# A change to a kernel

A Trainium2 kernel in Tile for eight cores. Each change is traced through the code before it is run; then its result is given, and at the end why.

## The inputs

From the reference program:

~~~python
kernel_name = 'mk_adaln_d1_jaxref_r8_c58ec4'
~~~

The reference program's inputs, by name, type and shape, before any split over the cores:

~~~text
L0_attn_x: bfloat16 [8, 512, 128]
L0_attn_wq: bfloat16 [1024, 128]
L0_attn_wk: bfloat16 [1024, 128]
L0_attn_wv: bfloat16 [1024, 128]
L0_attn_wo: bfloat16 [128, 1024]
L0_ffn_g_shared: bfloat16 [128]
L0_ffn_W1_s: bfloat16 [2, 128, 512]
L0_ffn_b1_s: bfloat16 [2, 512]
L0_ffn_W2_s: bfloat16 [2, 512, 128]
L0_ffn_b2_s: bfloat16 [2, 128]
L0_ffn_g_routed: bfloat16 [128]
L0_ffn_W1_r: bfloat16 [8, 128, 512]
L0_ffn_b1_r: bfloat16 [8, 512]
L0_ffn_W2_r: bfloat16 [8, 512, 128]
L0_ffn_b2_r: bfloat16 [8, 128]
L0_ffn_centroids: bfloat16 [128, 8]
L0_c: bfloat16 [8, 128]
L0_wmod: bfloat16 [128, 768]
~~~

## The kernel

This version passes the check below.

~~~python
from contextlib import ExitStack
from concourse import mybir, bass
import concourse.tile as tile
from concourse.masks import make_identity
AF = mybir.ActivationFunctionType
ALU = mybir.AluOpType
BF = mybir.dt.bfloat16
F32 = mybir.dt.float32
ET = mybir.EngineType
SHIFT = -40.0
PSUM = bass.MemoryType.PSUM
def input_shard_spec():
    b = ("core_a", "core_b", "hbm")
    return {"L0_attn_x": (b, None, None), "L0_c": (b, None)}
def bc(ap, shape):
    return ap.broadcast_to(shape)
def kernel(tc, ins, outs):
    nc = tc.nc
    out = outs[0]
    V, A, G, T = nc.vector, nc.scalar, nc.gpsimd, nc.tensor
    with ExitStack() as es:
        cp = es.enter_context(tc.tile_pool(name="const", bufs=1))
        wp = es.enter_context(tc.tile_pool(name="work", bufs=2))
        es.enter_context(tc.manual_schedule(engines={ET.PE, ET.Activation, ET.DVE, ET.Pool}))
        xin = ins["L0_attn_x"]
        X0 = cp.tile([128, 128], BF, name="X0")
        X1 = cp.tile([128, 3, 128], BF, name="X1")
        col = cp.tile([128, 3], BF, name="col")
        W3 = [cp.tile([128, 8, 128], BF, name=f"W{i}") for i in range(3)]
        wmA = cp.tile([128, 256], BF, name="wmA")
        wmB = cp.tile([128, 512], BF, name="wmB")
        wo = cp.tile([128, 1024], BF, name="wo")
        b1t = cp.tile([10, 512], BF, name="b1t")
        b2 = cp.tile([10, 128], BF, name="b2")
        cen = cp.tile([128, 8], BF, name="cen")
        W1 = cp.tile([128, 10, 512], BF, name="W1")
        W2 = cp.tile([128, 10, 4, 128], BF, name="W2")
        def xg(g):
            return X0[:] if g == 0 else X1[:, g - 1, :]
        def qkv(i, k):
            return dict(out=W3[i][:], in_=ins[k].rearrange("(b p) c -> p b c" if i == 2 else "(p b) c -> p b c", b=8))
        nc.sync.dma_start(out=X0[:], in_=xin[0].rearrange("(h q p) c -> q h p c", h=2, q=4)[0])
        nc.scalar.dma_start(out=col[:, 0:1], in_=ins["L0_c"].rearrange("a c -> c a"))
        G.dma_start(out=wmA[:], in_=ins["L0_wmod"][:, 0:256])
        nc.sync.dma_start(**qkv(0, "L0_attn_wq"))
        nc.sync.dma_start(**qkv(1, "L0_attn_wk"))
        nc.sync.dma_start(**qkv(2, "L0_attn_wv"))
        for hf in range(2):
            nc.sync.dma_start(out=X1[64 * hf:64 * hf + 64], in_=xin[0, 256 * hf + 64:256 * hf + 256, :].rearrange("(g p) c -> p g c", p=64))
        nc.sync.dma_start(out=wmB[:], in_=ins["L0_wmod"][:, 256:768])
        nc.sync.dma_start(out=wo[:], in_=ins["L0_attn_wo"][:, :])
        nc.sync.dma_start(out=col[:, 1:2], in_=ins["L0_ffn_g_shared"][:].rearrange("(c a) -> c a", a=1))
        nc.sync.dma_start(out=col[:, 2:3], in_=ins["L0_ffn_g_routed"][:].rearrange("(c a) -> c a", a=1))
        nc.sync.dma_start(out=cen[:], in_=ins["L0_ffn_centroids"][:, :])
        nc.sync.dma_start(out=b1t[0:2, :], in_=ins["L0_ffn_b1_s"][:, :])
        nc.sync.dma_start(out=b1t[2:10, :], in_=ins["L0_ffn_b1_r"][:, :])
        nc.sync.dma_start(out=W1[:, 0:2], in_=ins["L0_ffn_W1_s"].rearrange("e c h -> c e h"))
        nc.sync.dma_start(out=W1[:, 2:10], in_=ins["L0_ffn_W1_r"].rearrange("e c h -> c e h"))
        nc.sync.dma_start(out=W2[:, 0:2], in_=ins["L0_ffn_W2_s"].rearrange("e (p k) c -> p e k c", k=4))
        nc.sync.dma_start(out=W2[:, 2:10], in_=ins["L0_ffn_W2_r"].rearrange("e (p k) c -> p e k c", k=4))
        nc.sync.dma_start(out=b2[0:8, :], in_=ins["L0_ffn_b2_r"][:, :])
        nc.sync.dma_start(out=b2[8:10, :], in_=ins["L0_ffn_b2_s"][:, :])
        A.preload_act_table_set("natural_log_exp_and_others")
        warm = cp.tile([128, 512], BF, name="warm")
        V.memset(warm[:], 0.0)
        idf = cp.tile([128, 128], F32, name="idf")
        make_identity(nc, idf[:])
        idb = cp.tile([128, 128], BF, name="idb")
        G.tensor_copy(idb[:], idf[:])
        mhalf = cp.tile([128, 3, 1], F32, name="mhalf")
        G.memset(mhalf[:], -0.5)
        ebase = cp.tile([128, 8], F32, name="ebase")
        G.memset(ebase[:], 2.718281828459045)
        hT, QT, KT, VA, OT = [], [], [], [], []
        for g in range(4):
            hT.append(cp.tile([128, 128], BF, name=f"hT{g}"))
            QT.append(cp.tile([128, 2, 16, 32], BF, name=f"QT{g}"))
            KT.append(cp.tile([128, 2, 16, 32], BF, name=f"KT{g}"))
            VA.append(cp.tile([128, 2, 2, 4, 65], BF, name=f"VA{g}"))
            OT.append(cp.tile([128, 8, 128], BF, name=f"OT{g}"))
            G.memset(VA[g][:, :, :, :, 64:65], 1.0)
        WT = [cp.tile([128, 1024], BF, name=f"WT{i}") for i in range(3)]
        WoT = cp.tile([128, 8, 128], BF, name="WoT")
        mrow = cp.tile([128, 4, 128], F32, name="mrow")
        gbb = cp.tile([128, 128], BF, name="gbb")
        saca = cp.tile([128, 2], F32, name="saca")
        b1T = cp.tile([128, 4, 10], F32, name="b1T")
        cenf = cp.tile([128, 8], F32, name="cenf")
        Rall = cp.tile([128, 8, 2, 4, 1], F32, name="Rall")
        xT = cp.tile([128, 512], BF, name="xT")
        lg = cp.tile([128, 4, 8], F32, name="lg")
        pw = cp.tile([128, 4, 8], F32, name="pw")
        nl = cp.tile([128, 4, 8], F32, name="nl")
        bounce = nc.dram_tensor("bounce", [512, 128], F32)
        base4 = cp.tile([128, 4, 128], F32, name="base4")
        psI = tc.tile_pool(name="psI", bufs=1, space=PSUM)
        pi_ = psI.__enter__()
        bk = [pi_.tile([128, 512], F32, name=f"bk{i}") for i in range(8)]
        def mt(shape, dt, name):
            return pm_.tile(shape, dt, tag="m", name=name)
        def small(name, n=1):
            return wp.tile([128, n], F32, tag=name, name=name)
        def rstd_pool(var, eps, tag):
            e, r = small(tag + "e"), small(tag + "r")
            G.tensor_scalar(e[:], var, eps, None, op0=ALU.add)
            G.tensor_tensor(r[:], e[:], mhalf[:, 0], op=ALU.pow)
            return r
        def rstd_act(var, eps, tag):
            e, r = small(tag + "e"), small(tag + "r")
            A.activation(e[:], var, AF.Ln, bias=eps)
            A.activation(r[:], e[:], AF.Exp, scale=-0.5)
            return r
        def stats(x, mv):
            st = small("bs6", 6)
            V.bn_stats(st[:], x)
            V.bn_aggr(mv, st[:])
        def ln1_t(g, xn):
            pt = mt([128, 128], BF, "pt")
            T.transpose(pt[:], xn[:], idb[:])
            return pt
        def ln1_b(g, pt):
            V.tensor_scalar(hT[g][:], pt[:], saca[:, 1:2], saca[:, 0:1], op0=ALU.mult, op1=ALU.add)
        def wtr(i, pa, pb):
            for b in range(8):
                T.transpose((pa if b < 5 else pb)[:, 128 * (b % 5):128 * (b % 5) + 128], W3[i][:, b, :], idb[:])
        def wev(i, pa, pb):
            for cp_, p, lo, n in ((V.tensor_copy, pa, 0, 5), (A.copy, pb, 5, 3)):
                cp_(WT[i][:].rearrange("h (c b q) -> h b c q", b=8, c=16)[:, lo:lo + n], p[:, 0:128 * n].rearrange("h (b c q) -> h b c q", b=n, c=16))
        def qkm(g, i, half, pq):
            for c in range(8):
                pos = 4 * (c % 2) + c // 2
                for hf in range(2):
                    T.matmul(pq[64 * hf:64 * hf + 64, 64 * pos:64 * pos + 64], lhsT=WT[i][:, 64 * (8 * half + c):64 * (8 * half + c) + 64],
                             rhs=hT[g][:, 64 * hf:64 * hf + 64], start=True, stop=True)
        def qkc(g, i, half, pq, copy, pp=slice(0, 2), lo=0, hi=8):
            copy((QT, KT)[i][g][:, pp, 8 * half + lo:8 * half + hi, :], pq[:].rearrange("p (c q t) -> p q c t", c=8, q=2)[:, pp, lo:hi, :])
        def qk(g, i, half, copy):
            pq = mt([128, 512], F32, "pq")
            qkm(g, i, half, pq)
            qkc(g, i, half, pq, copy)
        def vproj(g, hf, copy):
            wv = WT[2][:].rearrange("p (i j r) -> p i j r", i=2, j=4)
            pv = mt([128, 512], F32, "pv")
            for pp in range(2):
                for j in range(4):
                    T.matmul(pv[32 * j:32 * j + 32, 256 * pp:256 * pp + 256], lhsT=hT[g][:, 64 * hf + 32 * pp:64 * hf + 32 * pp + 32],
                             rhs=wv[:, :, j, :], start=True, stop=True, tile_position=(0, 32 * j))
            copy(VA[g][:, hf, :, :, 0:64], pv[:].rearrange("p (a b d) -> p a b d", a=2, b=4))
        VS = {}
        def vfull(g, hf, copy):
            if hf == 0:
                VS[g] = wp.tile([128, 16, 65], BF, tag="VS", name="VS")
                G.memset(VS[g][:, :, 64:65], 1.0)
            if hf < 2:
                pv = mt([128, 512], F32, "pv")
                T.matmul(pv[:], lhsT=hT[g][:], rhs=WT[2][:, 512 * hf:512 * hf + 512], start=True, stop=True)
                copy(VS[g][:].rearrange("p (j k) d -> p j k d", j=4)[:, :, 2 * hf:2 * hf + 2, 0:64], pv[:].rearrange("p (j r d) -> p j r d", j=4, r=2))
            if hf == 2:
                vb = nc.dram_tensor(f"vb{g}", [128, 1040], BF)
                nc.sync.dma_start(out=vb[:, :], in_=VS[g][:].rearrange("p c d -> p (c d)"))
                for h in range(4):
                    nc.sync.dma_start(out=VA[g][:, h // 2, h % 2, :, :].rearrange("p k d -> p (k d)"),
                                      in_=vb[32 * h:32 * h + 32, :].rearrange("t (j x) -> j t x", j=4))
        St, Pt, Ot = {}, {}, {}
        def S_(n):
            q, jb = n // 4, n % 4
            g, pp = q // 2, q % 2
            S = St[n] = ps_.tile([128, 2, 512], F32, tag="s", name="S")
            for hd in range(2):
                T.matmul(S[:, hd, :], lhsT=KT[g][64 * hd:64 * hd + 64, pp, 4 * jb:4 * jb + 4, :],
                         rhs=QT[g][64 * hd:64 * hd + 64, pp, :, :], start=True, stop=True)
        def E_(n):
            P = Pt[n] = wp.tile([128, 2, 512], BF, tag="P", name="P", bufs=6)
            A.activation(P[:], St.pop(n)[:], AF.Exp, scale=0.125, bias=SHIFT)
        def AV_(n):
            q, jb = n // 4, n % 4
            g, pp = q // 2, q % 2
            if jb == 0:
                Ot[q] = po_.tile([128, 2, 512], F32, tag="o", name="O")
            P = Pt.pop(n)
            O = Ot[q][:, :, 0:260].rearrange("p h (b d) -> p h b d", b=4)
            if n > 23 and jb < 3:
                T.matmul(Ot[q][:, 0, 260:512], lhsT=idb[:], rhs=warm[:, 0:252], start=(jb == 0), stop=False, skip_group_check=True)
            for hd in range(2):
                for ib in range(4):
                    T.matmul(O[:, hd, ib, :], lhsT=P[:, hd, 128 * ib:128 * ib + 128], rhs=VA[g][:, hd, pp, jb, :],
                             start=(jb == 0 and ib == 0 and not (n > 23 and hd == 0)), stop=(jb == 3 and ib == 3), skip_group_check=True)
            if jb == 3:
                norm(q)
        Ons = {}
        def norm(q):
            O = Ot.pop(q)[:, :, 0:260].rearrange("p h (b d) -> p h b d", b=4)
            V.reciprocal(Rall[:, q], O[:, :, :, 64:65])
            On = Ons[q] = wp.tile([128, 2, 4, 64], BF, tag="On", name="On", bufs=4)
            V.tensor_mul(On[:], O[:, :, :, 0:64], bc(Rall[:, q], [128, 2, 4, 64]))
        def otr(q):
            g, pp = q // 2, q % 2
            pT = mt([128, 2, 2, 128], BF, "pT")
            for hd in range(2):
                for i2 in range(2):
                    T.transpose(pT[:, hd, i2, :], Ons[q][:, hd, 2 * i2:2 * i2 + 2, :], idb[:])
            dst = OT[g][:].rearrange("p k (h q t) -> p h k q t", h=2, q=2)[:, :, :, pp, :]
            V.tensor_copy(dst, pT[:].rearrange("p h i (c t) -> p h (i c) t", c=4))
        st = [dict() for _ in range(4)]
        def post1(g):
            py = st[g]["py"] = mt([128, 128], F32, "py")
            T.matmul(py[:], lhsT=idb[:], rhs=xg(g), start=True, stop=False)
            for k in range(8):
                T.matmul(py[:], lhsT=OT[g][:, k, :], rhs=WoT[:, k, :], start=False, stop=(k == 7))
        def post2(g):
            py = st[g]["py"]
            mv = small("mv", 2)
            stats(py[:], mv[:])
            x1 = st[g]["x1"] = wp.tile([128, 128], F32, tag="x1", name="x1")
            V.tensor_copy(x1[:], py[:])
            r = rstd_pool(mv[:, 1:2], 1e-5, "b")
            u = st[g]["u"] = wp.tile([128, 128], F32, tag="u", name="u")
            G.tensor_scalar(u[:], x1[:], mv[:, 0:1], r[:], op0=ALU.subtract, op1=ALU.mult)
            G.tensor_mul(u[:], u[:], mrow[:, 2, :])
            G.tensor_add(u[:], u[:], mrow[:, 1, :])
        def msq(u, eps=0.0):
            junk = wp.tile([128, 128], F32, tag="junk", name="junk")
            ms = small("ms")
            V.tensor_tensor_reduce(junk[:], u[:], u[:], 1.0 / 128, eps, op0=ALU.mult, op1=ALU.add, accum_out=ms[:])
            return ms
        def post3(g):
            u = st[g]["u"]
            r2 = rstd_pool(msq(u)[:], 1.1920929e-07, "c")
            ur = st[g]["ur"] = wp.tile([128, 128], BF, tag="ur", name="ur")
            G.tensor_scalar(ur[:], u[:], r2[:], None, op0=ALU.mult)
        def post4(g, copy=V.tensor_copy):
            pt = mt([128, 128], BF, "ptu")
            T.transpose(pt[:], st[g]["ur"][:], idb[:])
            copy(xT[:].rearrange("c (h q t) -> c h q t", h=2, q=4)[:, :, g, :], pt[:].rearrange("c (h t) -> c h t", h=2))
        def post5(g):
            u, x1 = st[g]["u"], st[g]["x1"]
            pu = mt([128, 128], F32, "pu")
            T.transpose(pu[:], u[:], idf[:])
            uT = st[g]["uT"] = wp.tile([128, 128], F32, tag="uT", name="uT")
            V.tensor_copy(uT[:], pu[:])
            if g < 3:
                base(g)
        def base(g):
            u, x1 = st[g]["u"], st[g]["x1"]
            bs = wp.tile([128, 128], F32, tag="bs", name="bs")
            G.tensor_mul(bs[:], u[:], mrow[:, 3, :])
            G.tensor_add(bs[:], bs[:], x1[:])
            for hf in range(2):
                nc.sync.dma_start(out=bounce[256 * hf + 64 * g:256 * hf + 64 * g + 64, :], in_=bs[64 * hf:64 * hf + 64, :])
        def post6(g):
            pl = mt([128, 8], F32, "pl")
            T.matmul(pl[:], lhsT=st[g]["uT"][:], rhs=cenf[:], start=True, stop=True)
            V.tensor_copy(lg[:, g, :], pl[:])
            V.tensor_scalar(nl[:, g, :], lg[:, g, :], -1.0, 87.0, op0=ALU.mult, op1=ALU.min)
            if g == 1:
                later.append(lambda: A.activation(pw[:, 0:2, :], nl[:, 0:2, :], AF.Exp))
        def pwr(g):
            G.tensor_tensor(pw[:, g, :], ebase[:], nl[:, g, :], op=ALU.pow)
        def chain1(g):
            py = st[g]["py"]
            mv = small("mv", 2)
            stats(py[:], mv[:])
            r = rstd_pool(mv[:, 1:2], 1e-5, "b")
            tt = wp.tile([128, 128], F32, tag="tt", name="tt")
            V.scalar_tensor_tensor(tt[:], in0=py[:], scalar=mv[:, 0:1], in1=mrow[:, 2, :], op0=ALU.subtract, op1=ALU.mult)
            x1 = st[g]["x1"] = wp.tile([128, 128], F32, tag="x1", name="x1")
            V.tensor_copy(x1[:], py[:])
            st[g]["tt"], st[g]["r"] = tt, r
        def chain2(g):
            u = st[g]["u"] = wp.tile([128, 128], F32, tag="u", name="u")
            V.scalar_tensor_tensor(u[:], in0=st[g]["tt"][:], scalar=st[g]["r"][:], in1=mrow[:, 1, :], op0=ALU.mult, op1=ALU.add)
            r2 = st[g]["r2"] = small("cr")
            G.tensor_tensor(r2[:], msq(u, 1.1920929e-07)[:], mhalf[:, 0], op=ALU.pow)
        def chain3(g):
            ur = st[g]["ur"] = wp.tile([128, 128], BF, tag="ur", name="ur")
            V.tensor_scalar(ur[:], st[g]["u"][:], st[g]["r2"][:], None, op0=ALU.mult)
        def warmup(k, n=512):
            for _ in range(k):
                T.matmul(bk[7][:, 0:n], lhsT=warm[:, 0:128], rhs=warm[:, 0:n], start=True, stop=True)
        warmup(7)
        mv0 = cp.tile([128, 2], F32, name="mv0")
        stats(X0[:], mv0[:])
        r0 = rstd_act(mv0[:, 1:2], 1e-5, "a")
        cf = small("cf")
        sl = small("sl")
        shl = cp.tile([128, 2], BF, name="shl")
        V.tensor_scalar(cf[:], col[:, 0:1], -87.0, None, op0=ALU.max)
        A.activation(sl[:], cf[:], AF.Exp, scale=-1.0)
        xn0 = wp.tile([128, 128], BF, tag="xn0", name="xn0")
        V.tensor_scalar(xn0[:], X0[:], mv0[:, 0:1], r0[:], op0=ALU.subtract, op1=ALU.mult)
        V.tensor_scalar(sl[:], sl[:], 1.0, None, op0=ALU.add)
        V.reciprocal(sl[:], sl[:])
        V.tensor_scalar(cf[:], col[:, 0:1], 1.0, None, op0=ALU.mult)
        V.tensor_scalar(shl[:, 0:1], sl[:], cf[:], None, op0=ALU.mult)
        V.scalar_tensor_tensor(shl[:, 1:2], in0=sl[:], scalar=cf[:], in1=shl[:, 0:1], op0=ALU.mult, op1=ALU.subtract)
        pt0 = bk[0][:].bitcast(BF)
        T.transpose(pt0[:, 0:128], xn0[:], idb[:])
        pm = bk[1]
        pwb = [bk[i][:].bitcast(BF) for i in range(2, 6)]
        wtr(0, pwb[0], pwb[1])
        warmup(2)
        for k in range(2):
            for q in range(2):
                T.matmul(pm[:, k:k + 1], lhsT=wmA[:, 128 * k:128 * k + 128], rhs=shl[:, q:q + 1], start=(q == 0), stop=(q == 1))
        wev(0, pwb[0], pwb[1])
        V.tensor_copy(saca[:, 0:1], pm[:, 0:1])
        V.tensor_scalar(saca[:, 1:2], pm[:, 1:2], 1.0, None, op0=ALU.add)
        V.tensor_scalar(hT[0][:], pt0[:, 0:128], saca[:, 1:2], saca[:, 0:1], op0=ALU.mult, op1=ALU.add)
        wtr(1, pwb[2], pwb[3])
        qkm(0, 0, 0, bk[6])
        qkm(0, 0, 1, bk[7])
        wev(1, pwb[2], pwb[3])
        qkc(0, 0, 0, bk[6], V.tensor_copy, slice(0, 1))
        qkc(0, 0, 1, bk[7], A.copy, slice(0, 1))
        qkm(0, 1, 0, bk[0])
        qkm(0, 1, 1, bk[1])
        qkc(0, 1, 0, bk[0], V.tensor_copy, slice(0, 1))
        qkc(0, 0, 1, bk[7], A.copy, slice(1, 2))
        qkc(0, 0, 0, bk[6], A.copy, slice(1, 2))
        qkc(0, 1, 1, bk[1], V.tensor_copy, slice(0, 1))
        qkc(0, 1, 0, bk[0], V.tensor_copy, slice(1, 2))
        qkc(0, 1, 1, bk[1], V.tensor_copy, slice(1, 2))
        psI.__exit__(None, None, None)
        pm_ = es.enter_context(tc.tile_pool(name="psM", bufs=2, space=PSUM, reuse_waits="tile"))
        psO = tc.tile_pool(name="psO", bufs=1, space=PSUM, reuse_waits="tile", side="right")
        po_ = psO.__enter__()
        psS = tc.tile_pool(name="psS", bufs=2, space=PSUM, reuse_waits="tile")
        ps_ = psS.__enter__()
        def wvt():
            p2 = mt([128, 1024], BF, "pw2")
            for b in range(8):
                T.transpose(p2[:, 128 * b:128 * b + 128], W3[2][:, b, :], idb[:])
            V.tensor_copy(WT[2][:], p2[:])
        S_(0)
        E_(0)
        S_(1)
        bg = {n: [] for n in range(33)}
        mvs = cp.tile([128, 3, 2], F32, name="mvs")
        r13 = cp.tile([128, 3, 1], F32, name="r13")
        xns = [cp.tile([128, 128], BF, name=f"xn{g}") for g in range(1, 4)]
        def ln1_next(gs, E):
            for g in gs:
                stats(X1[:, g, :], mvs[:, g, :])
            r = r13[:, gs[0]:gs[-1] + 1]
            G.tensor_scalar(r, mvs[:, gs[0]:gs[-1] + 1, 1:2], 1e-5, None, op0=ALU.add)
            G.tensor_tensor(r, r, mhalf[:, 0:len(gs)], op=ALU.pow)
            return lambda: [E.tensor_scalar(xns[g][:], X1[:, g, :], mvs[:, g, 0:1], r13[:, g], op0=ALU.subtract, op1=ALU.mult) for g in gs]
        def late_const():
            prow = mt([128, 512], F32, "prow")
            for q in range(2):
                T.matmul(prow[:], lhsT=bc(shl[:, q:q + 1], [128, 128]), rhs=wmB[:], start=(q == 0), stop=(q == 1))
            return prow
        def late_sign():
            for k in (0, 3):
                m = mrow[:, k, :]
                ge = wp.tile([128, 128], F32, tag="ge", name="ge")
                lt = wp.tile([128, 128], F32, tag="lt", name="lt")
                hi = wp.tile([128, 128], F32, tag="hi", name="hi")
                lo = wp.tile([128, 128], F32, tag="lo", name="lo")
                G.tensor_scalar(ge[:], m, 0.0, None, op0=ALU.is_ge)
                G.tensor_scalar(lt[:], m, 0.0, None, op0=ALU.is_lt)
                G.tensor_scalar(hi[:], m, 0.25, None, op0=ALU.max)
                G.tensor_scalar(lo[:], m, -0.25, None, op0=ALU.min)
                G.tensor_mul(ge[:], ge[:], hi[:])
                G.tensor_mul(lt[:], lt[:], lo[:])
                G.tensor_add(m, ge[:], lt[:])
            G.tensor_scalar(mrow[:, 2, :], mrow[:, 2, :], 1.0, None, op0=ALU.add)
            G.tensor_copy(gbb[:], mrow[:, 3, :])
        def late_b1():
            p = mt([128, 4, 10], BF, "pb1")
            for k in range(4):
                T.transpose(p[:, k, :], b1t[:].rearrange("e (p k) -> e k p", k=4)[:, k, :], idb[0:10, 0:10])
            V.tensor_copy(b1T[:], p[:])
            G.tensor_copy(cenf[:], cen[:])
        def w1s(e0, e1):
            V.tensor_scalar(W1[:, e0:e1], W1[:, e0:e1], col[:, 1 + (e0 >= 2):2 + (e0 >= 2)], None, op0=ALU.mult)
        def w2s(e):
            V.tensor_mul(W2[:, e], W2[:, e], bc(gbb[:].rearrange("p (a c) -> p a c", a=1), [128, 4, 128]))
        def w2p(e):
            G.tensor_mul(W2[:, e], W2[:, e], bc(gbb[:].rearrange("p (a c) -> p a c", a=1), [128, 4, 128]))
        def b2s():
            G.tensor_mul(b2[:], b2[:], gbb[0:10, :])
        def add(n, f, *a):
            bg[n].append(lambda: f(*a))
        def hTn(g):
            ln1_b(g, ln1_t(g, xns[g - 1]))
        def ga_wo(h):
            p = mt([128, 512], BF, "pwo")
            for k in range(4):
                T.transpose(p[:, 128 * k:128 * k + 128], wo[:, 512 * h + 128 * k:512 * h + 128 * k + 128], idb[:])
            V.tensor_mul(WoT[:, 4 * h:4 * h + 4], p[:].rearrange("p (k c) -> p k c", k=4), bc(mrow[:, 0:1, :], [128, 4, 128]))
        C = V.tensor_copy
        later = []
        def D(dst, src):
            later.append(lambda: A.copy(dst, src))
        ctx = {}
        add(0, lambda: ctx.__setitem__("x1", ln1_next([0], V)))
        add(0, wvt)
        add(1, vproj, 0, 0, D)
        add(1, lambda: ctx["x1"]())
        add(2, vproj, 0, 1, C)
        add(2, hTn, 1)
        add(3, lambda: D(mrow[:], late_const()[:].rearrange("p (k c) -> p k c", k=4)))
        add(3, lambda: ln1_next([1, 2], G)())
        add(4, qk, 1, 0, 0, C)
        add(4, qk, 1, 0, 1, D)
        add(5, late_sign)
        add(5, qk, 1, 1, 0, C)
        add(6, qk, 1, 1, 1, C)
        add(7, vproj, 1, 0, D)
        add(8, hTn, 2)
        add(8, vproj, 1, 1, C)
        add(13, ga_wo, 0)
        add(15, ga_wo, 1)
        add(13, late_b1)
        add(14, hTn, 3)
        add(18, w1s, 0, 1)
        add(19, w1s, 2, 3)
        add(22, w1s, 3, 4)
        for g in (1, 2):
            b = 8 * g
            add(b + (g == 1), vfull, g + 1, 0, D)
            add(b + 1, vfull, g + 1, 1, C)
            add(b + 3, vfull, g + 1, 2, None)
            add(b + 3, qk, g + 1, 0, 0, C)
            add(b + 4, qk, g + 1, 0, 1, D)
            bg[b + 5].insert(0, lambda g=g: qk(g + 1, 1, 0, C))
            add(b + 7, qk, g + 1, 1, 1, C)
        for q in range(7):
            bg[4 * q + 6 - (q == 5) + (q == 6)].insert(0, lambda q=q: otr(q))
        for g, t in enumerate(((17, 18, 20, 21, 23, 24), (24, 25, 26, 27, 28, None), (26, 27, 28, 29, None, None))):
            add(t[0], post1, g)
            bg[t[1]].insert(0, lambda g=g: chain1(g))
            add(t[2], chain2, g)
            add(t[3], chain3, g)
            if t[4]:
                bg[t[4]].insert(0, lambda g=g: (post4(g), post5(g)))
            if t[5]:
                add(t[5], post6, g)
        add(19, b2s)
        add(15, w2p, 0)
        add(16, w2p, 2)
        add(19, w2p, 3)
        add(22, w2p, 4)
        add(25, w1s, 4, 5)
        avs = {3: [0], 4: [1, 2], 5: [3], 6: [4, 5]}
        for q in range(2, 8):
            avs[4 * q + 1] = []
            avs[4 * q + 2] = [4 * q, 4 * q + 1]
        avs[30], avs[31] = [28, 29, 30], []
        for n in range(7, 32):
            avs.setdefault(n, [n - 1])
        for n in range(32):
            if n + 1 < 32 and n > 0:
                S_(n + 1)
            if n > 0:
                E_(n)
            for f in later:
                f()
            later.clear()
            if n == 30:
                post6(1)
            for k in avs.get(n, []):
                AV_(k)
            for f in bg[n]:
                f()
        psS.__exit__(None, None, None)
        psH = es.enter_context(tc.tile_pool(name="psH", bufs=4, space=PSUM, reuse_waits="tile"))
        acc = cp.tile([128, 4, 128], F32, name="acc")
        G4 = cp.tile([128, 4, 10], F32, name="G4")
        gT = cp.tile([10, 512], F32, name="gT")
        gTb = cp.tile([10, 512], BF, name="gTb")
        GTs, Ys = {}, {}
        ORD = [0, 2, 3, 4, 5, 6, 7, 8, 9, 1]
        def up(i, lo=0, hi=256, rep=1):
            e, hb = ORD[i // 4], i % 4
            if i not in GTs:
                GTs[i] = wp.tile([128, 512], BF, tag="gl", name="gl", bufs=18)
            n = hi - lo
            H = psH.tile([128, 2, n], F32, tag="h", name="H")
            for _ in range(rep):
                T.matmul(H[:], lhsT=W1[:, e, :].rearrange("c (p k) -> c k p", k=4)[:, hb, :],
                         rhs=xT[:].rearrange("c (h t) -> c h t", h=2)[:, :, lo:hi], start=True, stop=True)
            A.activation(GTs[i][:].rearrange("p (h t) -> p h t", h=2)[:, :, lo:hi], H[:], AF.Gelu, bias=b1T[:, hb, e:e + 1])
        def down(i):
            k, hb = i // 4, i % 4
            e = ORD[k]
            if hb == 0:
                Ys[k] = psY.tile([128, 4, 128], F32, tag="y", name="Y")
            for t in range(4):
                T.matmul(Ys[k][:, t, :], lhsT=GTs[i][:].rearrange("h (p t) -> h t p", t=4)[:, t, :], rhs=W2[:, e, hb, :],
                         start=(hb == 0 and t == 0), stop=(hb == 3 and t == 3), skip_group_check=True)
        def router():
            sc = wp.tile([128, 4, 8], F32, tag="sc", name="sc")
            m8 = wp.tile([128, 4, 8], F32, tag="m8", name="m8")
            mk = wp.tile([128, 4, 8], F32, tag="mk", name="mk")
            sm = wp.tile([128, 4, 1], F32, tag="sm", name="sm")
            gt = wp.tile([128, 4, 10], F32, tag="gt", name="gt")
            V.memset(gt[:, :, 8:10], 1.0)
            for g in range(4):
                V.max(m8[:, g, :], lg[:, g, :])
            V.tensor_tensor(mk[:], lg[:], bc(m8[:, :, 1:2], [128, 4, 8]), op=ALU.is_ge)
            V.tensor_scalar(sc[:], pw[:], 1.0, None, op0=ALU.add)
            V.reciprocal(sc[:], sc[:])
            V.reduce_sum(sm[:], sc[:], axis=mybir.AxisListType.X)
            V.tensor_mul(mk[:], mk[:], sc[:])
            V.reciprocal(sm[:], sm[:])
            V.tensor_mul(gt[:, :, 0:8], mk[:], bc(sm[:], [128, 4, 8]))
            return gt
        def router1(gt):
            pg = mt([10, 4, 128], F32, "pg")
            for g in range(4):
                T.transpose(pg[:, g, :], gt[:, g, :], idf[:])
            V.tensor_copy(gT[:].rearrange("e (h q t) -> e q h t", h=2, q=4), pg[:].rearrange("e q (h t) -> e q h t", h=2))
            G.tensor_copy(gTb[:], gT[:])
        def router2():
            p4 = mt([128, 4, 10], F32, "p4")
            for t in range(4):
                T.transpose(p4[:, t, :], gT[:].rearrange("e (p t) -> e t p", t=4)[:, t, :], idf[0:10, 0:10])
            V.tensor_copy(G4[:], p4[:])
        def bias2():
            pb = mt([128, 4, 128], F32, "pb")
            for t in range(4):
                T.matmul(pb[:, t, :], lhsT=gTb[:].rearrange("e (p t) -> e t p", t=4)[:, t, :], rhs=b2[:], start=True, stop=True)
            V.tensor_add(acc[:], acc[:], pb[:])
        def combine(k):
            e = ORD[k]
            for t in range(4):
                V.scalar_tensor_tensor(acc[:, t, :], in0=Ys[k][:, t, :], scalar=G4[:, t, e - 2:e - 1], in1=acc[:, t, :], op0=ALU.mult, op1=ALU.add)
        ones = cp.tile([128, 1], BF, name="ones")
        G.memset(ones[:], 1.0)
        okh = cp.tile([128, 64], BF, name="okh")
        okl = cp.tile([128, 64], BF, name="okl")
        cnt = cp.tile([1, 1], F32, name="cnt")
        flag = cp.tile([1, 1], mybir.dt.int32, name="flag")
        def guard0():
            R = Rall[:].rearrange("p q h b a -> p (q h b a)")
            G.tensor_scalar(okh[:], R, 1e25, None, op0=ALU.is_le)
            G.tensor_scalar(okl[:], R, 1e-30, None, op0=ALU.is_ge)
            G.tensor_mul(okh[:], okh[:], okl[:])
        def guard1():
            pk = guard["pk"] = mt([1, 64], F32, "pk")
            T.matmul(pk[:], lhsT=ones[:], rhs=okh[:], start=True, stop=True)
        def guard2():
            V.reduce_sum(cnt[:], guard["pk"][:], axis=mybir.AxisListType.X)
            V.tensor_scalar(flag[:], cnt[:], 8191.5, None, op0=ALU.is_lt)
        guard = {}
        NE = 12
        AV_(31)
        post4(2, A.copy)
        for i in range(4):
            up(i, 0, 192)
        otr(7)
        post5(2)
        up(4, 0, 192)
        post1(3)
        chain1(3)
        w1s(5, 6)
        post6(2)
        for i in range(5, NE):
            up(i, 0, 192, 1 if i < NE - 1 else 5)
        chain2(3)
        w1s(6, 7)
        chain3(3)
        post4(3)
        post5(3)
        pwr(2)
        post6(3)
        pwr(3)
        base(3)
        psO.__exit__(None, None, None)
        psY = es.enter_context(tc.tile_pool(name="psY", bufs=2, space=PSUM, side="right", reuse_waits="tile"))
        L = 4
        for i in range(NE):
            up(i, 192, 256)
            if i >= L:
                down(i - L)
            if i == 8:
                V.tensor_copy(acc[:], Ys[0][:])
                nc.sync.dma_start(out=base4[:], in_=bounce[:, :].rearrange("(p t) c -> p t c", t=4))
        gt = router()
        guard0()
        for i in range(NE, 40 + L):
            if i < 40:
                up(i)
            down(i - L)
            k = (i - L) // 4
            if (i - L) % 4 == 1:
                if k + 2 < 10:
                    w2s(ORD[k + 2])
                if k + 4 < 10:
                    w1s(ORD[k + 4], ORD[k + 4] + 1)
            if i == NE + 1:
                router1(gt)
            if i == 20:
                guard1()
            if i == 24:
                guard2()
            if i == NE + 3:
                router2()
                combine(1)
            if i == NE + 6:
                bias2()
            if (i - L) % 4 == 3:
                if 1 < k < 9:
                    combine(k)
                if k == 5:
                    V.tensor_add(acc[:], acc[:], base4[:])
        OB = [cp.tile([128, 2, 128], BF, name=f"OB{h}") for h in range(2)]
        def final():
            for h in range(2):
                V.tensor_add(OB[h][:], Ys[9][:, 2 * h:2 * h + 2, :], acc[:, 2 * h:2 * h + 2, :])
        final()
        def exact_pair(q):
            g, pp = q // 2, q % 2
            On = Ons[q] = wp.tile([128, 2, 4, 64], BF, tag="On", name="On", bufs=4)
            for hd in range(2):
                for ib in range(4):
                    hs = slice(64 * hd, 64 * hd + 64)
                    S = psH.tile([128, 512], F32, tag="h", name="Sx")
                    T.matmul(S[:], lhsT=QT[g][hs, pp, 4 * ib:4 * ib + 4, :], rhs=KT[g][hs, pp, :, :], start=True, stop=True)
                    mx, ls = small("mx"), small("ls")
                    V.reduce_max(mx[:], S[:], axis=mybir.AxisListType.X)
                    V.tensor_scalar(mx[:], mx[:], -0.125, None, op0=ALU.mult)
                    P = wp.tile([128, 512], BF, tag="Px", name="Px")
                    A.activation(P[:], S[:], AF.Exp, scale=0.125, bias=mx[:], accum_out=ls[:])
                    V.reciprocal(ls[:], ls[:])
                    pT = mt([128, 4, 128], BF, "pPT")
                    for jb in range(4):
                        T.transpose(pT[:, jb, :], P[:, 128 * jb:128 * jb + 128], idb[:])
                    PT = wp.tile([128, 4, 128], BF, tag="PTx", name="PTx")
                    V.tensor_copy(PT[:], pT[:])
                    O = psY.tile([128, 64], F32, tag="y", name="Ox")
                    for jb in range(4):
                        T.matmul(O[:], lhsT=PT[:, jb, :], rhs=VA[g][:, hd, pp, jb, 0:64], start=(jb == 0), stop=(jb == 3))
                    V.tensor_scalar(On[:, hd, ib, :], O[:], ls[:], None, op0=ALU.mult)
            otr(q)
        def exact():
            for g in range(4):
                exact_pair(2 * g)
                exact_pair(2 * g + 1)
                post1(g)
                chain1(g)
                chain2(g)
                chain3(g)
                post4(g)
                post5(g)
                post6(g)
                if g > 1:
                    pwr(g)
                if g == 3:
                    base(g)
            for f in later:
                f()
            later.clear()
            nc.sync.dma_start(out=base4[:], in_=bounce[:, :].rearrange("(p t) c -> p t c", t=4))
            gt = router()
            router1(gt)
            router2()
            GTs.clear()
            for k in range(10):
                for hb in range(4):
                    up(4 * k + hb)
                for hb in range(4):
                    down(4 * k + hb)
                if k == 0:
                    V.tensor_add(acc[:], Ys[0][:], base4[:])
                    bias2()
                elif k < 9:
                    combine(k)
            final()
        bad = nc.values_load(flag[0:1, 0:1], min_val=0, max_val=1)
        with tc.If(bad > 0):
            exact()
        every = [cp.tile([128, 8, 256], BF, name=f"every{h}") for h in range(2)]
        with tc.collective(replica_groups=[list(range(8))], shared_outs=[e[:] for e in every], sems=2) as cc:
            for h in range(2):
                cc.remote_dma_broadcast_einops(every[h][:], OB[h][:].rearrange("p g c -> p (g c)"), remote_sem=cc.sems[h], repeat="R p f -> S p R f")
            for h in range(2):
                cc.wait_inc(cc.sems[h], 16, acquire=[every[h][:]])
        for h in range(2):
            nc.sync.dma_start(out=out.rearrange("b (p t) c -> p b t c", t=4)[:, :, 2 * h:2 * h + 2, :], in_=every[h][:].rearrange("p b (t c) -> p b t c", t=2))
~~~

## The check

Each version is built for the chip and then run in the instruction-level simulator with its race detector on. The run must end, and the outputs must be finite and agree with the reference within bounds. A version can fail by a data race, a semaphore race, a deadlock, NaN or inf, wrong values, a read of memory that it has not written, or a refusal by the build. The simulator fills memory that was never written with NaN and refuses most reads of bytes that still belong to an earlier tile. Tile gives a tile its slot at its first write; tiles of one tag take their slots in the order in which the code first writes them, while other ready work may be reordered; a deadlock over slots is found when the kernel is built.

## Change 1, to the kernel above

~~~diff
--- before.py
+++ after.py
@@ -486,7 +486,7 @@
             k, hb = i // 4, i % 4
             e = ORD[k]
             if hb == 0:
-                Ys[k] = psY.tile([128, 4, 128], F32, tag="y", name="Y")
+                Ys[k] = mt([128, 4, 128], F32, "Ym") if k == 3 else psY.tile([128, 4, 128], F32, tag="y", name="Y")
             for t in range(4):
                 T.matmul(Ys[k][:, t, :], lhsT=GTs[i][:].rearrange("h (p t) -> h t p", t=4)[:, t, :], rhs=W2[:, e, hb, :],
                          start=(hb == 0 and t == 0), stop=(hb == 3 and t == 3), skip_group_check=True)
@@ -590,16 +590,16 @@
                     w2s(ORD[k + 2])
                 if k + 4 < 10:
                     w1s(ORD[k + 4], ORD[k + 4] + 1)
-            if i == NE + 1:
+            if i == NE + 3:
                 router1(gt)
-            if i == 20:
+            if i == 24:
                 guard1()
             if i == 24:
                 guard2()
-            if i == NE + 3:
+            if i == NE + 5:
                 router2()
                 combine(1)
-            if i == NE + 6:
+            if i == NE + 8:
                 bias2()
             if (i - L) % 4 == 3:
                 if 1 < k < 9:
~~~

### Trace

1. The hunks in order.
   - `down`: for `k == 3` the accumulator `Ys[3]` moves from pool `psY` (tag "y", 2 slots) to `mt` (pool `psM`, tag "m", 2 slots). The shape stays [128, 4, 128] F32, 2 KiB per partition, one bank.
   - `router1(gt)` moves from `i == NE + 1` = 13 to `NE + 3` = 15 (tile `pg`, tag "m", writes `gT`, `gTb`).
   - `guard1` moves from 20 to 24 (tile `pk`, tag "m"); `guard2` stays at 24.
   - `router2(); combine(1)` moves from 15 to `NE + 5` = 17 (tile `p4`, tag "m", writes `G4`; `combine(1)` reads `G4`, `Ys[1]`, `acc`).
   - `bias2` moves from 18 to `NE + 8` = 20 (tile `pb`, tag "m", reads `gTb`, adds to `acc`).

2. Slots of "y". Through the first loop (i = 0..11, L = 4), `down(0)` at i = 4 takes Y0 and `down(4)` at i = 8 takes Y1. Y0 is released by `V.tensor_copy(acc[:], Ys[0][:])` at i = 8. At i = 12 `down(8)` takes Y2 in Y0's slot. Y1 is read by `combine(1)`, now at i = 17. Does `down(12)` at i = 16 wait for a slot before that? No: k = 3 now takes an "m" tile. The next "y" tile is Y4 at i = 20, `down(16)`, and `combine(1)` at 17 stands before it. No cycle on "y".

3. Slots of "m" in first-write order: `pg` (15), `Ym` (16), `p4` (17), `pb` (20), `pk` (24). `p4` takes `pg`'s slot, freed by the copy into `gT` in `router1`. `pb` takes `p4`'s slot, freed by `V.tensor_copy(G4[:], p4[:])` at i = 17, before 20. `pk` takes `Ym`'s slot, whose last reader is `combine(3)`: i − L = 15, so i = 19, before 24. Each release precedes the next taker on PE and DVE, so there is no deadlock here.

4. Is the accumulation of `Ym` safe? `first_mm` clears the whole bank's bits, but two live tiles never share a bank, and `p4` lies in the other slot. The flags `start=(hb == 0 and t == 0)` are unchanged. This is sound, and the operand is legal: a matmul writes PSUM, and `V.scalar_tensor_tensor` has one PSUM tensor input.

5. `G4`: who writes it before each read? The writer in the main path is `V.tensor_copy(G4[:], p4[:])` in `router2`, now at i = 17. Readers are `scalar=G4[:, t, e - 2:e - 1]` in `combine(k)`. The call `if 1 < k < 9: combine(k)` under `if (i - L) % 4 == 3` runs, among others, at these trips:
   - i = 15: i − L = 11, 11 % 4 = 3, k = 2, so `combine(2)` runs.
   - i = 19: `combine(3)`.
   - i = 39: k = 8, `combine(8)`.

   So `combine(2)` comes at i = 15, two trips before `router2`. In the old text the `router2` block at i = 15 stood above it in the same trip and closed the read; now the same trip holds only `router1`.

6. Can anything else fill `G4` or move the read? `G4` is created by `cp.tile([128, 4, 10], F32, name="G4")` with no memset. `exact()` calls `router2` too, but only later, under `tc.If(bad > 0)`. DVE is named in `tc.manual_schedule(engines=...)`, so its code order is kept: `combine(2)`'s four instructions are issued ahead of the copy into `G4`. Dependencies are taken from program order, so the later copy becomes a write after the read and not its source. With e = ORD[2] = 3, column 1 of `G4` is read unwritten for t = 0..3.

7. What follows from that read: the scalar is NaN fill, or the tile has no slot yet because its first write has not come. If it were let through, `acc` would become NaN in every column, and `final()` would carry that into `OB` and the output. Either way the read itself is first.

8. The remaining places. `bias2` at 20 reads `gTb`, written after `router1` at 15, and `acc` additions commute up to rounding. `guard2` at 24 follows `guard1` in the same trip, and its `V.reduce_sum` waits on the matmul. In `exact()`, `down` for k = 3 fills `Ym` and `combine(3)` drains it before later "m" tiles. `combine(1)` at 17 reads `G4` right after its copy, with `Ys[1]` still held. All of these close.

9. Weighing: the slot plan of the change holds, but `combine(2)` at i = 15 reads `G4` before any write, certain on every schedule because DVE order is fixed. The forecast is a read of never-written memory; a NaN in the output would be its consequence if the read were not caught itself.

Verdict before the run: it reads memory that it has not written, or goes out of bounds (chance of passing: 3 in 100).

### Result

The version read memory that it had not written, or went out of bounds.

~~~text
concourse.bass_interp.WorkerFailure: Worker process crashed during simulation: 1 (exit code 1), 2 (exit code 1), 3 (exit code 1), 4 (exit code 1), 5 (exit code 1), 6 (exit code 1), 7 (exit code 1), 8 (exit code 1)
Worker 1 raised RuntimeError: Attempt to read data for sbuf tensor G4_1334 (id: 163) accessed memory that's uninitialized
(The other workers' errors are in this exception's `raised`, and on stderr.)
~~~

## Trying a fix

Step 5 found it: `G4_1334` in the message is the tile `G4`, read by `combine(2)` at i = 15 before `router2` at 17. The repair must place `combine(2)` behind that copy; moving it keeps the delayed router.

~~~diff
--- before.py
+++ after.py
@@ -600,8 +600,9 @@
                 router2()
                 combine(1)
+                combine(2)
             if i == NE + 8:
                 bias2()
             if (i - L) % 4 == 3:
-                if 1 < k < 9:
+                if 2 < k < 9:
                     combine(k)
                 if k == 5:
~~~

Every main-path `combine` now follows the copy into `G4`, and `combine(2)` still runs exactly once. `Ys[2]` is complete after `down(11)` at i = 15 and is held until 17; its slot is next wanted by Y5 at i = 24, and Y1's by Y4 at 20. The "m" order stays `pg`, `Ym`, `p4`, `pb`, `pk`, each with an earlier release. The remaining risk is an unseen second fault in the moved router or in `exact()`, and it looks small. Chance of passing: 92 in 100.

The patched version passed the check.

The run confirms that the order of `router2`, `combine(1)` and `combine(2)` at i = 17 passes with the delayed router and `Ys[3]` in "m"; the patched version was not run on a chip. The patch cures the fault and keeps every hunk of the change. It holds `Ys[2]` until i = 17 instead of draining it at i = 15. No run tested the slot move or the later `guard1` and `bias2` alone.

## Why change 1 failed

The rule, from the code and the message: a dependency is taken from program order, so a later write cannot feed an earlier read. In the passing kernel `router2` stood at i = 15, above the `combine(k)` call of the same trip, and that placement alone protected the read.

A chip would be harmed, though not run: leftover SBUF bytes would scale `Ys[2]` into `acc`, and so into `OB`.

The trace in hindsight. The forecast was right. Step 5 decided it, and its trip numbers recount correctly. Step 6 ruled out another writer; its fixed DVE order rests on reading `tc.manual_schedule` without its body printed, though program order alone decides the read. Step 7 left open NaN fill or a missing slot; the message settles it as an uninitialized read, caught before any output. The trips in steps 2 and 3 recount correctly: `Ym` drained at i = 19 before `pk` at 24, Y1 at 17 before Y4 at 20. They agree with the pass of the patched version, which keeps those trips.

To carry over. When a producer call is moved to a later trip of an unrolled loop, list by hand the trips of every consumer left under a separate condition, such as a modulo test, and check that none falls before the new trip, or above the producer within that trip.
